# A change to a kernel

A Trainium2 kernel in raw Bass. Each change is traced through the code before it is run; then its result is given, and at the end why.

## The inputs

The reference program's inputs, by name, type and shape:

~~~text
L0_attn_inputs: float32 [4, 1024, 128]
L0_attn_nu_log: float32 [128]
L0_attn_theta_log: float32 [128]
L0_attn_B_re: float32 [128, 128]
L0_attn_B_im: float32 [128, 128]
L0_attn_C_re: float32 [128, 128]
L0_attn_C_im: float32 [128, 128]
L0_attn_D: float32 [128]
L0_attn_gamma_log: float32 [128]
L0_ffn_router_w: float32 [8, 128]
L0_ffn_router_b: float32 [8]
L0_ffn_w1: float32 [8, 1024, 128]
L0_ffn_b1: float32 [8, 1024]
L0_ffn_w2: float32 [8, 128, 512]
L0_ffn_b2: float32 [8, 128]
~~~

## The kernel

This version passes the check below. Parts that the changes do not touch are left out, as marked.

~~~python
from contextlib import ExitStack
from itertools import islice
import concourse.bass as bass
from concourse import mybir
FP32 = mybir.dt.float32
FP16 = mybir.dt.float16
I32 = mybir.dt.int32
ACT = mybir.ActivationFunctionType
ALU = mybir.AluOpType
AX = mybir.AxisListType.X
P = 128
BATCH, SEQ = 4, 1024
TOK = BATCH * SEQ
GT = SEQ // P
NE, HID, TOPK = 8, 512, 2
HB = HID // P
SLOT = 256
NTILE = TOPK * TOK // SLOT + NE - 1
REG = TOK + SLOT
ROWW = P + 2
WS = 16.0
OUTSIDE = 1 << 20
BIG = 3.0e38
TWO_PI = 6.283185307179586
PI = 3.14159274
LOG2_E, LN2_HIGH, LN2_LOW = 1.4426950408889634, 0.693359375, -2.12194440e-4
TWO_PI_PARTS = (6.28125, 0.0019350051879882812, 3.0199159819e-7)
EPS = 1e-5
BUFS = 4
LAG = 2
STEP = 4
METAS = 8
STAGED = 4
AHEAD_2 = 10
FIRST_PAUSE, SECOND_PAUSE = 6, 12
APART = 3
LATE = BATCH - 1
RANKED, LISTED = 5, 10
SEGS = BATCH * NE
WHOLE = [(TOPK * SEQ * (g + 1) - NE * (SLOT - 1) + SLOT - 1) // SLOT for g in range(BATCH - 1)]
FIRST_OF = [0] + WHOLE
KNOWN = WHOLE[LATE - 1]
NOWHERE = NE * NE * REG + NE - 1
HALF = SEQ // 2
CHUNK = 4
NC = SEQ // CHUNK
CQ = GT // CHUNK
TURNS = SEQ.bit_length() - 1
def macaron_block(nc, x, nu_log, theta_log, b_re, b_im, c_re_t, c_im_t, d_vec, gamma_log,
                  router_t, router_b, w1_t, b1_t, w2_t, b2, out):
    ctx = ExitStack()
    with ctx:
        def sb(name, shape, dt=FP32):
            return ctx.enter_context(nc.sbuf_tensor(name, shape, dt))
        def sem(name):
            return ctx.enter_context(nc.semaphore(name))
        rows_dram = [nc.dram_tensor(f"rows{f}", [NE * REG + SLOT, ROWW], FP32, kind="Internal").ap() for f in range(2)]
        y_dram = [nc.dram_tensor(f"y{f}", [TOPK * TOK, P], FP32, kind="Internal").ap() for f in range(2)]
# ... lines 59 to 70 left out
        before = sb("before", [P, P], FP16)
# ... lines 72 to 158 left out
        bank = [ctx.enter_context(nc.psum_tensor(f"bank{i}", [P, 512], FP32)) for i in range(8)]
# ... lines 160 to 175 left out
        s_tr = sem("s_tr")
        s_xnt = sem("s_xnt")
        s_hi = sem("s_hi")
        s_low = sem("s_low")
# ... lines 180 to 219 left out
        order = [("ffn", 0, g) for g in range(BATCH)]
        order += [("lru", 0, 0), ("lru", 0, 1)]
        for g in range(BATCH):
            order += [("ffn", 1, g)] + ([("lru", 0, g + 2)] if g + 2 < BATCH else [])
        number = {inst: n for n, inst in enumerate(order)}
        def xnt_of(n):
            kind, f, g = order[n]
            return g % 2 if kind == "lru" else 2
        def sent_before(f, tile):
            count = lambda n: (n - tile % STEP + STEP - 1) // STEP
            return f * count(NTILE) + count(tile)
        def rank_bank(g):
            return t_ps[0] if g == LATE else rank_ps
        def logit_bank(f, g):
            return t_ps[1] if (f, g) == (1, LATE) else logit_ps
        def count_bank(n):
            return t_ps[1] if n == 2 else count_ps
        def list_row(n):
            return t_ps[1][0:1, SEGS:SEGS + NTILE] if n == 2 else list_ps[0:1, 0:NTILE]
        def wait(eng, semaphore, value):
            if not (isinstance(value, int) and value <= 0):
                eng.wait_ge(semaphore, value)
        def expert_tiles(f, tile):
            for t in range(NTILE):
                tile(t, lambda u: f * NTILE + t + u, lambda u, each: each * sent_before(f, t + u))
# ... lines 245 to 269 left out
                def pad(e):
                    row0 = sp.value_load(pad_i[0:1, f, e:e + 1], min_val=0, max_val=NE * REG - SLOT)
                    sp.dma_start(rows_dram[f][bass.ds(row0, SLOT), :].rearrange("(p r) w -> p r w", r=2),
                                 padrow[:, :, :]).then_inc(s_pad, 16)
                def pad_end():
                    sp.dma_start(rows_dram[f][NE * REG:NE * REG + SLOT, :].rearrange("(p r) w -> p r w", r=2),
                                 padrow[:, :, :]).then_inc(s_pad, 16)
# ... lines 277 to 321 left out
        def _(pool):
# ... lines 323 to 338 left out
            def send_row(f, g, i):
                k, t = i // GT, i % GT
                if i == 0:
                    pool.wait_ge(s_slot, f * BATCH + g + 1)
                if i == GT:
                    pool.wait_ge(s_row, f * BATCH + g + 1)
                if i in (FIRST_PAUSE, SECOND_PAUSE) and g + 1 < (BATCH if f == 0 else LATE):
                    pool.wait_ge(s_logit if i == FIRST_PAUSE else s_rank, f * BATCH + g + 2)
                pool.indirect_dma_start(
                    out=rows_dram[f], out_offset=bass.IndirectOffsetOnAxis(ap=slot_i[:, k, f, g, t:t + 1], axis=0),
                    in_=rows[:, k, g, t, :], in_offset=None).then_inc(s_sent[g], 16)
            last_row = pool.to_reg(TOPK * TOK - 1)
            def apart(t, j, n):
                if t + APART < NTILE:
                    pool.wait_ge(s_up[j], n(APART + 1))
            def send_y(f, t, n):
                pool.wait_ge(s_yout, n(1))
                pool.sem_inc(s_ygo, 1)
                for r in range(2):
                    if r == 1:
                        apart(t, 0, n)
                    pool.indirect_dma_start(
                        out=y_dram[f],
                        out_offset=bass.IndirectOffsetOnAxis(ap=meta_i[:, t % METAS, r, 0:1], axis=0),
                        in_=yout[:, t % STEP, r, :], in_offset=None, bounds_check=last_row,
                        oob_is_err=False).then_inc(s_ysent[t % STEP], 16)
            for f in range(2):
                each = [(g, i) for g in range(BATCH) for i in range(TOPK * GT)]
                ahead = 2 * TOPK * GT + AHEAD_2
                for g, i in each[:ahead]:
                    send_row(f, g, i)
                later = iter(each[ahead:])
                def tile(t, n, dma):
                    send_y(f, t, n)
                    for j, (g, i) in enumerate(islice(later, 0 if f > 0 and t in (3, 4) else 2)):
                        apart(t, j + 1, n)
                        send_row(f, g, i)
                expert_tiles(f, tile)
        @block.scalar
        def _(act_e):
            def normalise(n):
                kind, f, g = order[n]
                act_e.wait_ge(s_rstd, n + 1)
                if n >= 2:
                    act_e.wait_ge(s_tr, 2 * (n - 1))
                    kind2, f2, g2 = order[n - 2]
                    if kind2 == "ffn":
                        act_e.wait_ge(s_low, f2 * BATCH + g2 + 1)
                for t in range(GT):
                    ins = nc.scalar.activation(xn[:, n % 2, t, :], xres[:, g, t, :], ACT.Identity,
                                               scale=rstd[:, n % 2, t:t + 1], bias=shift[:, n % 2, t:t + 1])
                    if t % 4 == 3:
                        ins.then_inc(s_xn, 1)
            def transposed(n):
                kind, f, g = order[n]
                if kind == "ffn" and f * BATCH + g > 0:
                    act_e.wait_ge(s_logit, f * BATCH + g)
                if kind == "lru" and g >= 2:
                    act_e.wait_ge(s_cx, 2 * (g - 1))
                for c in range(2):
                    act_e.wait_ge(s_tr, 2 * n + c + 1)
                    nc.scalar.copy(xnt[:, xnt_of(n), c * HALF:(c + 1) * HALF], t_ps[c][:, :]).then_inc(s_xnt, 1)
            def high_part(f, g):
                n = number["ffn", f, g]
                act_e.wait_ge(s_xn, 2 * n + 2)
                if f > 0:
                    act_e.wait_ge(s_sent[g], 16 * TOPK * GT)
                nc.scalar.copy(rows16[:, 0, g, :, 0:P], xn[:, n % 2, :, :]).then_inc(s_hi, 1)
            def rows_of(f, g):
                normalise(number["ffn", f, g])
                transposed(number["ffn", f, g])
                high_part(f, g)
            def table_for(function, n):
                nc.scalar.activation(unused[:, n:n + 1], ones8[:, 0:1], function)
            def second_row(f, g):
                act_e.wait_ge(s_low, f * BATCH + g + 1)
                nc.scalar.copy(rows16[:, 1, g, :, :], rows16[:, 0, g, :, :]).then_inc(s_row, 1)
            def exp_dif(f, g):
                q = f * BATCH + g
                act_e.wait_ge(s_dif, q + 1)
                nc.scalar.activation(edif[:, q % 2, :], dif[:, q % 2, :], ACT.Exp).then_inc(s_edif, 1)
            def weight_high(e):
                act_e.wait_ge(s_w[e % STAGED], 32 * (e // STAGED + 1))
                nc.scalar.mul(w1h[:, e * 2 * HID:(e + 1) * 2 * HID], wst[:, e % STAGED, 0:2 * HID], WS).then_inc(s_wh, 1)
                nc.scalar.mul(w2h[:, e * HB * P:(e + 1) * HB * P], wst[:, e % STAGED, 2 * HID:], WS).then_inc(s_wh, 1)
            act_e.wait_ge(s_ones, 1)
            table_for(ACT.Exp, 0)
            def second_bias():
                act_e.wait_ge(s_small, 16 * 10)
                nc.scalar.mul(b2b[:, 1, :], b2b[:, 0, :], WS * WS).then_inc(s_b2, 1)
                act_e.wait_ge(s_b2, 1)
                nc.scalar.copy(b2h[:, 0, 0:NE * P], b2b[:, 1, :]).then_inc(s_b2, 1)
                act_e.wait_ge(s_b2, 2)
                nc.scalar.mul(b2h[:, 1, 0:NE * P], b2h[:, 0, 0:NE * P], ident[0:2, 0:1]).then_inc(s_b2, 1)
            rows_of(0, 0)
            for g in range(BATCH):
                if g + 1 < BATCH:
                    normalise(number["ffn", 0, g + 1])
                    high_part(0, g + 1)
                    if g > 0:
                        weight_high(g - 1)
                    transposed(number["ffn", 0, g + 1])
                else:
                    second_bias()
                    for e in range(BATCH - 2, NE - 3):
                        weight_high(e)
                exp_dif(0, g)
                second_row(0, g)
            for e in range(NE - 3, NE):
                weight_high(e)
            def gates(t, j, n):
                act_e.wait_ge(s_up[j], n(1))
                nc.scalar.activation(gate[:, j, :], up_ps[j][:, 0:SLOT], ACT.Silu, scale=1.0 / WS,
                                     bias=bias[:, t % STEP, j:j + 1]).then_inc(s_gate[j], 1)
            def act_high(t, half, n):
                act_e.wait_ge(s_act[2 * half + 1], n(1))
                if half == 0:
                    wait(act_e, s_down, n(1 - BUFS))
                nc.scalar.copy(acth[:, t % BUFS, 2 * half:2 * half + 2, :],
                               act[:, 2 * half:2 * half + 2, :]).then_inc(s_acth[half], 1)
            def weighted(t, n, dma):
                act_e.wait_ge(s_meta[t % STEP], dma(STEP, 16))
                wait(act_e, s_ysent[t % STEP], dma(0, 32))
                act_e.wait_ge(s_down, n(1))
                for r in range(2):
                    ins = nc.scalar.mul(yout[:, t % STEP, r, :], y_ps[t % 2][:, r * P:(r + 1) * P],
                                        meta[:, t % METAS, r, 1:2])
                ins.then_inc(s_yout, 1)
            def tile(f, t, n, dma):
                act_e.wait_ge(s_bias[t % STEP], dma(STEP, 16))
                gates(t, 0, n)
                if t >= 1:
                    act_high(t - 1, 1, lambda u: n(u - 1))
                gates(t, 1, n)
                gates(t, 2, n)
                act_high(t, 0, n)
                gates(t, 3, n)
                if t >= LAG:
                    weighted(t - LAG, lambda u: n(u - LAG), lambda u, each: dma(u - LAG, each))
                if f > 0 and t == 0:
                    high_part(1, LATE)
                if f > 0 and t == 1:
                    transposed(number["ffn", 1, LATE])
                if f > 0 and t == 4:
                    second_row(1, LATE)
            for f in range(2):
                if f > 0:
                    table_for(ACT.Exp, 2)
                    for i in range(2):
                        act_e.wait_ge(s_btr, i + 1)
                        nc.scalar.copy(bt_pow[:, i, :, :].rearrange("p k d -> p (k d)"), y_ps[i][:, :]).then_inc(s_bt, 1)
                    act_e.wait_ge(s_btr, 3)
                    nc.scalar.copy(k_lag[:, :, :].rearrange("p k d -> p (k d)"), up_ps[3][:, :]).then_inc(s_bt, 1)
                    for g in range(2):
                        normalise(number["lru", 0, g])
                        transposed(number["lru", 0, g])
                    for g in range(LATE):
                        rows_of(1, g)
                        if g + 2 < BATCH:
                            normalise(number["lru", 0, g + 2])
                            transposed(number["lru", 0, g + 2])
                        exp_dif(1, g)
                        second_row(1, g)
                table_for(ACT.Silu, 1 + 2 * f)
                if f > 0:
                    normalise(number["ffn", 1, LATE])
                act_e.wait_ge(s_tab, f + 1)
                expert_tiles(f, lambda *tile_of: tile(f, *tile_of))
                act_high(NTILE - 1, 1, lambda u: f * NTILE + NTILE - 1 + u)
                for t in range(NTILE - LAG, NTILE):
                    weighted(t, lambda u: f * NTILE + t + u, lambda u, each: each * sent_before(f, t + u))
        @block.vector
        def _(dve):
            count = [0]
            def link(ins):
                count[0] += 1
                ins.then_inc(s_chain, 1)
                dve.wait_ge(s_chain, count[0])
            def linked(ins):
                count[0] += 1
                ins.then_inc(s_chain, 1)
                done = count[0]
                yield
                dve.wait_ge(s_chain, done)
            def together(*chains):
                chains = list(chains)
                while chains:
                    for chain in list(chains):
                        if next(chain, "ended") == "ended":
                            chains.remove(chain)
            V = nc.vector
            def over_e(a):
                return a.unsqueeze(2).to_broadcast([P, GT, NE])
            def over_t(a):
                return a.unsqueeze(1).to_broadcast([P, GT, NE])
            V.memset(ones8[:, :], 1.0).then_inc(s_ones, 1)
            V.memset(seen[:, :, 0, :], 0.0)
            link(V.memset(padrow[:, :, :], 0.0))
            link(V.memset(b2p[:, :], 0.0))
            link(V.memset(padrow[:, :, P:P + 1].bitcast(I32), OUTSIDE))
            V.memset(ones32[:, :], 1.0)
            V.memset(round_up[:, 0:BATCH - 1, :], 0.0)
            V.memset(round_up[:, BATCH - 1, :], float(SLOT - 1))
            V.memset(whole[:, 0, :], 0.0)
            V.memset(first[:, 0:1], 0.0)
            V.memset(behind[:, SEGS:], 0.0)
            V.memset(shift_of[:, 0:1], 0.0)
            V.memset(place[:, SEGS:], float(NOWHERE))
            dve.wait_ge(s_pool, 9)
            link(V.tensor_copy(rev_f[:, :], rev_i[:, :]))
            for g in range(BATCH):
                V.scalar_tensor_tensor(place[:, g * NE:(g + 1) * NE], rev_f[:, NE:2 * NE], float(NE), rev_f[:, 0:NE],
                                       ALU.mult, ALU.subtract)
            V.tensor_scalar(tile_row[:, :], rev_f[:, 2 * NE:], float(NE * SLOT), None, ALU.mult)
            for k in range(TOPK):
                for g in range(BATCH):
                    ins = V.tensor_copy(rows[:, k, g, :, P:P + 1].bitcast(I32),
                                        dest_i[:, k, g, :].unsqueeze(2))
            link(ins)
            def measure(n):
                kind, f, g = order[n]
                for t in range(GT):
                    ins = V.bn_stats(bn[:, t, :], xres[:, g, t, :])
                link(ins)
                for t in range(GT):
                    ins = V.bn_aggr(mv[:, n % 4, t, :], bn[:, t, :])
                link(ins)
            def scales(n, count):
                if n + count > 2:
                    dve.wait_ge(s_xn, 2 * (n + count - 2))
                of = slice(n % 2, n % 2 + count)
                seen_of = mv[:, n % 4:n % 4 + count, :, :]
                r, r_i, half_i = rstd[:, of, :], rstd[:, of, :].bitcast(I32), guess_i[:, of, :]
                v, square, minus_half_v = [newton[:, i, of, :] for i in range(3)]
                yield from linked(V.tensor_scalar(v, seen_of[:, :, :, 1], EPS, None, ALU.add))
                V.tensor_scalar(minus_half_v, v, -0.5, None, ALU.mult)
                yield from linked(V.tensor_scalar(half_i, v.bitcast(I32), 1, None, ALU.logical_shift_right))
                yield from linked(V.tensor_scalar(r_i, half_i, -1.0, float(0x5f3759df), ALU.mult, ALU.add))
                for _ in range(3):
                    yield from linked(V.tensor_tensor(square, r, r, ALU.mult))
                    yield from linked(V.tensor_tensor(square, square, minus_half_v, ALU.mult))
                    yield from linked(V.scalar_tensor_tensor(r, square, 1.5, r, ALU.add, ALU.mult))
                V.scalar_tensor_tensor(shift[:, of, :], seen_of[:, :, :, 0], -1.0, r, ALU.mult, ALU.mult)\
                    .then_inc(s_rstd, count)
            def statistics(n):
                measure(n)
                together(scales(n, 1))
            def row_parts(f, g):
                n = number["ffn", f, g]
                dve.wait_ge(s_hi, f * BATCH + g + 1)
                V.tensor_tensor(rows16[:, 0, g, :, P:2 * P], xn[:, n % 2, :, :], rows16[:, 0, g, :, 0:P],
                                ALU.subtract).then_inc(s_low, 1)
            def pick(o, m):
                yield from linked(V.tensor_reduce(m[:, :], lg[:, :, :], AX, ALU.max))
                yield from linked(V.tensor_tensor(tmp8[:, :, :], lg[:, :, :], over_e(m[:, :]), ALU.is_ge))
                yield from linked(V.tensor_tensor(tmp8[:, :, :], tmp8[:, :, :], over_t(rev_f[:, 0:NE]), ALU.mult))
                yield from linked(V.tensor_reduce(rr[:, :], tmp8[:, :, :], AX, ALU.max))
                yield from linked(V.tensor_tensor(o[:, :, :], tmp8[:, :, :], over_e(rr[:, :]), ALU.is_equal))
            def choose(f, g):
                q = f * BATCH + g
                dve.wait_ge(s_logit, q + 1)
                yield from linked(V.tensor_tensor(lg[:, :, :], logit_bank(f, g)[:, 0:GT * NE].rearrange("p (t e) -> p t e", e=NE),
                                     over_t(rbb[:, :]), ALU.add))
                yield from pick(oh1, m1)
                yield from linked(V.scalar_tensor_tensor(lg[:, :, :].rearrange("p t e -> p (t e)"),
                                            oh1[:, :, :].rearrange("p t e -> p (t e)"), -BIG,
                                            lg[:, :, :].rearrange("p t e -> p (t e)"), ALU.mult, ALU.add))
                yield from pick(oh2, m2)
                V.tensor_tensor(dif[:, q % 2, :], m2[:, :], m1[:, :], ALU.subtract).then_inc(s_dif, 1)
                V.tensor_tensor(oh[:, q % 2, :, :], oh1[:, :, :], oh2[:, :, :], ALU.add).then_inc(s_oh, 1)
                dve.wait_ge(s_oh, q + 1)
                yield from linked(V.tensor_reduce(seen1[:, :], oh[:, q % 2, :, :].rearrange("p t e -> p e t"), AX, ALU.add))
                V.tensor_tensor(seen[:, f, g + 1, :], seen[:, f, g, :], seen1[:, :], ALU.add).then_inc(s_lg, 1)
            def row_weights(f, g):
                q = f * BATCH + g
                if (f, g) == (1, LATE):
                    yield from exponential(edif[:, q % 2, :], dif[:, q % 2, :], GT)
                else:
                    dve.wait_ge(s_edif, q + 1)
                yield from linked(V.tensor_scalar(den[:, :], edif[:, q % 2, :], 1.0, 2.0 * WS * WS, ALU.add, ALU.mult))
                yield from linked(V.reciprocal(wk[:, 0, :], den[:, :]))
                yield from linked(V.tensor_tensor(wk[:, 1, :], wk[:, 0, :], edif[:, q % 2, :], ALU.mult))
                for k in range(TOPK):
                    ins = V.tensor_copy(rows[:, k, g, :, P + 1:P + 2], wk[:, k, :].unsqueeze(2))
                yield from linked(ins)
            def slots(f, g):
                q = f * BATCH + g
                dve.wait_ge(s_rank, q + 1)
                yield from linked(V.tensor_tensor(slotf[:, :, :],
                                                  rank_bank(g)[:, 0:GT * NE].rearrange("p (t e) -> p t e", e=NE),
                                                  over_t(rev_f[:, NE:2 * NE]), ALU.add))
                for k, o in enumerate((oh1, oh2)):
                    ins = V.tensor_tensor(at_slot[:, k, :, :], slotf[:, :, :], o[:, :, :], ALU.mult)
                yield from linked(ins)
                for k in range(TOPK):
                    ins = V.tensor_reduce(slot1[:, k, :], at_slot[:, k, :, :], AX, ALU.add)
                yield from linked(ins)
                for k in range(TOPK):
                    ins = V.tensor_copy(slot_i[:, k, f, g, :], slot1[:, k, :])
                ins.then_inc(s_slot, 1)
            def weights_and_slots(f, g):
                together(row_weights(f, g), slots(f, g))
            def tile_table(n, seqs):
                dve.wait_ge(s_cnt, n + 1)
                segs = seqs * NE
                ends = segs + (1 if seqs == BATCH else 0)
                counts = count_bank(n)[:, 0:segs].rearrange("p (g e) -> p g e", e=NE)
                numbers = count_i[:, 0:seqs, :]
# ... lines 647 to 665 left out
            def tile_list(n, f, lo, hi):
                dve.wait_ge(s_listed, n + 1)
                yield from linked(V.tensor_copy(entry_i[:, lo:hi], list_row(n)[:, lo:hi]))
                V.tensor_scalar(tex_i[:, f, lo:hi], entry_i[:, lo:hi], NE - 1, None, ALU.bitwise_and)
                V.tensor_scalar(toff_i[:, f, lo:hi], entry_i[:, lo:hi], NE.bit_length() - 1, None,
                                ALU.logical_shift_right).then_inc(s_tab, 1)
            def weight_low(e):
                for i, (hi, lo, a, b) in enumerate(((w1h, w1l, 0, 2 * HID), (w2h, w2l, 2 * HID, 2 * HID + HB * P))):
                    w = b - a
                    dve.wait_ge(s_wh, 2 * e + i + 1)
                    V.scalar_tensor_tensor(lo[:, e * w:(e + 1) * w], wst[:, e % STAGED, a:b], WS, hi[:, e * w:(e + 1) * w],
                                           ALU.mult, ALU.subtract).then_inc(s_wl, 1)
# ... lines 678 to 699 left out
            def recurrence_tables():
# ... lines 701 to 720 left out
                for i in range(2, 18):
                    factorial *= i
                    by_power[(i + 1) % 2].insert(0, (-1.0 if (i // 2) % 2 else 1.0) / factorial)
                of_sine, of_cosine = by_power
                pair = ((sine, of_sine), (cosine, of_cosine))
# ... lines 726 to 782 left out
            def add_outputs(f, g):
                n = f * BATCH + g
                for k in range(TOPK):
                    dve.wait_ge(s_yin[n % 2][k], 16 * (n // 2 + 1))
                    ins = V.tensor_tensor(xres[:, g, :, :], xres[:, g, :, :], yin[:, n % 2, k, :, :], ALU.add)
                    if k < TOPK - 1:
                        link(ins)
                ins.then_inc(s_x1, 1)
                if f == 0:
                    dve.wait_ge(s_x1, n + 1)
# ... lines 793 to 814 left out
            def add_recurrence(g):
                for c in range(2):
                    dve.wait_ge(s_cx, 2 * g + c + 1)
                    sl = xres[:, g, 4 * c:4 * c + 4, :].rearrange("p t d -> p (t d)")
                    ins = V.tensor_tensor(sl, sl, y_ps[c][:, :], ALU.add)
                ins.then_inc(s_x2, 1)
                dve.wait_ge(s_x2, g + 1)
            def measured(n):
                kind, f, g = order[n]
                dve.wait_ge(s_xin[g], 32)
                for t in range(GT):
                    ins = V.bn_stats(bn[:, t, :], xres[:, g, t, :])
                    if t < GT - 1:
                        yield
                yield from linked(ins)
                for t in range(GT):
                    ins = V.bn_aggr(mv[:, n % 4, t, :], bn[:, t, :])
                    if t < GT - 1:
                        yield
                yield from linked(ins)
            together(measured(0))
            together(scales(0, 1))
            together(measured(1))
            together(scales(1, 1), measured(2))
            dve.wait_ge(s_route, 16 * 2)
            row_parts(0, 0)
            together(measured(3))
            together(choose(0, 0), scales(2, 1))
            weights_and_slots(0, 0)
            row_parts(0, 1)
            together(choose(0, 1), scales(3, 1))
            weights_and_slots(0, 1)
            weight_low(0)
            row_parts(0, 2)
            together(choose(0, 2))
            weight_low(1)
            weights_and_slots(0, 2)
            row_parts(0, 3)
            together(choose(0, 3))
            together(tile_table(0, BATCH))
            weight_low(2)
            together(tile_list(0, 0, 0, NTILE))
            dve.wait_ge(s_small, 16 * 10)
            V.tensor_scalar(b1g[:, :, HB:2 * HB], b1g[:, :, HB:2 * HB], WS, None, ALU.mult).then_inc(s_b1u, 1)
            dve.wait_ge(s_b2, 3)
            link(V.tensor_tensor(b2b[:, 0, :], b2b[:, 1, :], b2h[:, 0, 0:NE * P], ALU.subtract))
            V.scalar_tensor_tensor(b2p[0:2, :], b2b[:, 0, :], ident[0:2, 1:2], b2h[:, 1, 0:NE * P],
                                   ALU.mult, ALU.add).then_inc(s_b2, 1)
            for e in range(3, NE):
                weight_low(e)
            tables, late = recurrence_tables(), None
            def late_sequence():
                row_parts(1, LATE)
                yield 6
                yield from choose(1, LATE)
                yield
                weights, places = row_weights(1, LATE), slots(1, LATE)
                for chain in (weights, places):
                    yield from chain
                yield from tile_table(2, BATCH)
                yield 99
                yield from tile_list(2, 1, KNOWN, NTILE)
            def background(work, budget):
                while budget > 0:
                    budget -= next(work, budget) or 2
            def activate(t, j, n):
                wait(dve, s_actl[j // 2], n(0))
                dve.wait_ge(s_gate[j], n(1))
                V.scalar_tensor_tensor(act[:, j, :], up_ps[j][:, SLOT:], bias[:, t % STEP, HB + j:HB + j + 1],
                                       gate[:, j, :], ALU.add, ALU.mult).then_inc(s_act[j], 1)
            def act_low(t, half, n):
                dve.wait_ge(s_acth[half], n(1))
                h2 = slice(2 * half, 2 * half + 2)
                V.tensor_tensor(actl[:, t % BUFS, h2, :], act[:, h2, :], acth[:, t % BUFS, h2, :],
                                ALU.subtract).then_inc(s_actl[half], 1)
            def tile(f, t, n, dma):
                activate(t, 0, n)
                if t >= 1:
                    act_low(t - 1, 1, lambda u: n(u - 1))
                activate(t, 1, n)
                if f == 0 and t > 0:
                    background(tables, 4)
                if f > 0 and t > 2:
                    background(late, 8)
                activate(t, 2, n)
                act_low(t, 0, n)
                activate(t, 3, n)
                if f == 0 and t > 0:
                    background(tables, 4)
                if f > 0 and t > 2:
                    background(late, 8)
                if f == 0 and t == 0:
                    weights_and_slots(0, LATE)
            for f in range(2):
                if f > 0:
                    for g in range(2):
                        add_outputs(0, g)
                        statistics(number["lru", 0, g])
                    add_outputs(0, 2)
                    measure(number["lru", 0, 2])
                    recurrence(0)
                    add_outputs(0, 3)
                    measure(number["lru", 0, 3])
                    for g in range(BATCH):
                        ffn = number["ffn", 1, g]
                        add_recurrence(g)
                        measure(ffn)
                        scale = scales(ffn, 2 if g + 2 < BATCH else 1)
                        if 0 < g < BATCH - 1:
                            together(scale, row_weights(1, g - 1), slots(1, g - 1))
                        else:
                            together(scale)
                        if g + 1 < BATCH:
                            recurrence(g + 1)
                        if g < LATE:
                            row_parts(1, g)
                            together(choose(1, g))
                        if g == LATE - 1:
                            together(tile_table(1, LATE), row_weights(1, g), slots(1, g))
                            together(tile_list(1, 1, 0, KNOWN))
                if f > 0:
                    late = late_sequence()
                expert_tiles(f, lambda *tile_of: tile(f, *tile_of))
                act_low(NTILE - 1, 1, lambda u: f * NTILE + NTILE - 1 + u)
                for _ in late if f > 0 else tables:
                    pass
            for g in range(BATCH):
                add_outputs(1, g)
        @block.tensor
        def _(pe):
            T = nc.tensor
            def transpose_rows(n):
                for c in range(2):
                    pe.wait_ge(s_xn, 2 * n + c + 1)
                    if n >= 1:
                        pe.wait_ge(s_xnt, 2 * (n - 1) + c + 1)
                    for j in range(4):
                        ins = T.transpose(t_ps[c][:, j * P:(j + 1) * P], xn[:, n % 2, 4 * c + j, :], ident[:, :])
                    ins.then_inc(s_tr, 1)
            def logits(f, g):
                n, q = number["ffn", f, g], f * BATCH + g
                pe.wait_ge(s_xnt, 2 * n + 2)
                if q >= 1:
                    pe.wait_ge(s_oh, q)
                for t in range(GT):
                    ins = T.matmul(logit_bank(f, g)[:, t * NE:(t + 1) * NE], xnt[:, 2, t * P:(t + 1) * P], rwt[:, :],
                                   start=True, stop=True)
                ins.then_inc(s_logit, 1)
            def rank(f, g):
                q = f * BATCH + g
                pe.wait_ge(s_oh, q + 1)
                n = {(0, LATE): 0, (1, LATE - 1): 1, (1, LATE): 2}.get((f, g))
                if n is not None:
                    pe.wait_ge(s_lg, q + 1)
                    T.matmul(count_bank(n)[:, 0:(g + 1) * NE], ones16[:, :],
                             seen[:, f, 1:g + 2, :].rearrange("p g e -> p (g e)"),
                             start=True, stop=True).then_inc(s_cnt, 1)
                if q >= 1:
                    pe.wait_ge(s_slot, q)
                ranks = rank_bank(g)[:, 0:GT * NE].rearrange("p (t e) -> p t e", e=NE)
                T.matmul(ranks, before[:, :], oh[:, q % 2, :, :], start=True, stop=False)
                for t in range(GT - 1):
                    m = GT - 1 - t
                    T.matmul(ranks[:, t + 1:, :], ones16[:, :],
                             oh[:, q % 2, t, :].unsqueeze(1).to_broadcast([P, m, NE]), start=False, stop=False)
                T.matmul(ranks, ones16[:, :], seen[:, f, g, :].unsqueeze(1).to_broadcast([P, GT, NE]),
                         start=False, stop=True).then_inc(s_rank, 1)
            def tile_row_of(n):
                pe.wait_ge(s_entry, n + 1)
                T.matmul(list_row(n), entry[:, :], ident[:, 0:NTILE], start=True, stop=True).then_inc(s_listed, 1)
            pe.wait_ge(s_pool, 9)
            transpose_rows(0)
            pe.wait_ge(s_route, 16 * 2)
            for g in range(BATCH):
                logits(0, g)
                if g + 1 < BATCH:
                    transpose_rows(g + 1)
                rank(0, g)
            tile_row_of(0)
            def lru_matrices():
                pe.wait_ge(s_bpow, 1)
                pe.wait_ge(s_yout, NTILE)
                for i in range(2):
                    for k in range(CHUNK):
                        ins = T.transpose(y_ps[i][:, k * P:(k + 1) * P], b_pow[:, i, k, :], ident[:, :])
                    ins.then_inc(s_btr, 1)
                for k in range(CHUNK):
                    o = up_ps[3][:, k * P:(k + 1) * P]
                    if k == 0:
                        T.matmul(o, ident[:, :], diag_d[:, :], start=True, stop=False)
                    T.matmul(o, b_pow[:, 0, 0, :], c_pow[:, 0, k, :], start=(k > 0), stop=False)
                    ins = T.matmul(o, b_pow[:, 1, 0, :], c_pow[:, 1, k, :], start=False, stop=True)
                ins.then_inc(s_btr, 1)
            def bu(g):
                n = number["lru", 0, g]
                pe.wait_ge(s_xnt, 2 * n + 2)
                if g > 0:
                    pe.wait_ge(s_bud, g)
                tokens = xnt[:, xnt_of(n), :].rearrange("d (q j p) -> d j q p", q=CQ, j=CHUNK)
                for i in range(2):
                    for j in range(CHUNK):
                        ins = T.matmul(up_ps[i][:, 0:NC], bt_pow[:, i, CHUNK - 1 - j, :], tokens[:, j, :, :],
                                       start=(j == 0), stop=(j == CHUNK - 1))
                ins.then_inc(s_bu, 1)
            def cx(g, from_tokens):
                if from_tokens and g > 0:
                    pe.wait_ge(s_x2, g)
                if not from_tokens:
                    pe.wait_ge(s_prod, g + 1)
                for q in range(CQ):
                    for j in range(CHUNK):
                        o = y_ps[q][:, j * P:(j + 1) * P]
                        if from_tokens:
                            for i in range(j + 1):
                                t = q * CHUNK + i
                                T.matmul(o, xnt[:, g % 2, t * P:(t + 1) * P], k_lag[:, j - i, :],
                                         start=(j == 0 and i == 0), stop=False)
                        else:
                            for i in range(2):
                                ins = T.matmul(o, states[:, g % 2, i, q:q + CQ * (P - 1) + 1:CQ],
                                               c_pow[:, i, j + 1, :], start=False,
                                               stop=(j == CHUNK - 1 and i == 1))
                    if not from_tokens:
                        ins.then_inc(s_cx, 1)
            def expert_of(f, t):
                return nc.values_load(tex_i[0:1, f, t:t + 1], engines=[mybir.EngineType.PE], min_val=0,
                                      max_val=NE - 1,
                                      skip_runtime_bounds_check_because="VectorE made the table's experts: "
                                      "0 .. NE, and at most NE - 1")
            def up(e_reg, t, j, n):
                for half in range(2):
                    at = pe.snap(e_reg * (2 * HID) + (half * HID + j * P))
                    if half == 0:
                        wait(pe, s_act[j], n(0))
                    o = up_ps[j][:, half * SLOT:(half + 1) * SLOT]
                    T.matmul(o, w1h[:, bass.ds(at, P)], xt_t[:, t % STEP, 0, :], start=True, stop=False)
                    T.matmul(o, w1h[:, bass.ds(at, P)], xt_t[:, t % STEP, 1, :], start=False, stop=False)
                    ins = T.matmul(o, w1l[:, bass.ds(at, P)], xt_t[:, t % STEP, 0, :], start=False, stop=True)
                ins.then_inc(s_up[j], 1)
            def down(e_reg, t, c, n):
                if c == 0:
                    wait(pe, s_yout, n(-1))
                if c % 2 == 0:
                    pe.wait_ge(s_actl[c // 2], n(1))
                if c == 0:
                    bias_at = pe.snap(e_reg * P)
                    for r in range(2):
                        T.matmul(y_ps[t % 2][:, r * P:(r + 1) * P], ones16[:, :], b2p[:, bass.ds(bias_at, P)],
                                 start=(r == 0), stop=False)
                at = pe.snap(e_reg * (HB * P) + c * P)
                for r in range(2):
                    o = y_ps[t % 2][:, r * P:(r + 1) * P]
                    rs = slice(r * P, (r + 1) * P)
                    T.matmul(o, acth[:, t % BUFS, c, rs], w2h[:, bass.ds(at, P)], start=False, stop=False)
                    T.matmul(o, acth[:, t % BUFS, c, rs], w2l[:, bass.ds(at, P)], start=False, stop=False)
                    ins = T.matmul(o, actl[:, t % BUFS, c, rs], w2h[:, bass.ds(at, P)], start=False,
                                   stop=(c == HB - 1 and r == 1))
                if c == HB - 1:
                    ins.then_inc(s_down, 1)
            for f in range(2):
                b = f * NTILE
                if f > 0:
                    lru_matrices()
                    transpose_rows(number["lru", 0, 0])
                    pe.wait_ge(s_bt, 2)
                    bu(0)
                    transpose_rows(number["lru", 0, 1])
                    pe.wait_ge(s_bt, 3)
                    cx(0, True)
                    cx(0, False)
                    for g in range(BATCH):
                        if g + 1 < BATCH:
                            bu(g + 1)
                            cx(g + 1, True)
                        if g < LATE:
                            transpose_rows(number["ffn", 1, g])
                            logits(1, g)
                        if g + 2 < BATCH:
                            transpose_rows(number["lru", 0, g + 2])
                        if g + 1 < BATCH:
                            cx(g + 1, False)
                        if g < LATE:
                            rank(1, g)
                    tile_row_of(1)
                else:
                    pe.wait_ge(s_wl, 2 * NE)
                    pe.wait_ge(s_b2, 4)
                pe.wait_ge(s_tab, f + 1)
                expert = {0: expert_of(f, 0)}
                for t in range(NTILE + LAG):
                    if t < NTILE:
                        pe.wait_ge(s_xt[t % STEP], 16 * sent_before(f, t + STEP))
                    for j in range(HB):
                        if t < NTILE:
                            up(expert[t], t, j, lambda u: b + t + u)
                        if j == 1 and t + 1 < NTILE:
                            if f > 0 and t + 1 == KNOWN:
                                pe.wait_ge(s_tab, 3)
                            expert[t + 1] = expert_of(f, t + 1)
                        if t >= LAG:
                            down(expert[t - LAG], t - LAG, j, lambda u: b + t - LAG + u)
                    if f > 0 and t == 0:
                        transpose_rows(number["ffn", 1, LATE])
                    if f > 0 and t == 2:
                        logits(1, LATE)
                    if f > 0 and t == RANKED:
                        rank(1, LATE)
                    if f > 0 and t == LISTED:
                        tile_row_of(2)
def _laid_out(inputs):
    import numpy as np
    a = {k.replace("L0_", ""): np.asarray(v) for k, v in inputs.items()}
    col = lambda v: v.reshape(P, 1)
    row = lambda v: v.reshape(-1)
    return [
        ("x", a["attn_inputs"]), ("nu_log", col(a["attn_nu_log"])), ("theta_log", col(a["attn_theta_log"])),
        ("b_re", a["attn_B_re"]), ("b_im", a["attn_B_im"]),
        ("c_re_t", a["attn_C_re"].T), ("c_im_t", a["attn_C_im"].T),
        ("d_vec", col(a["attn_D"])), ("gamma_log", col(a["attn_gamma_log"])),
        ("router_t", a["ffn_router_w"].T), ("router_b", row(a["ffn_router_b"])),
        ("w1_t", a["ffn_w1"].transpose(2, 0, 1)),
        ("b1_t", a["ffn_b1"].reshape(NE, 2 * HB, P).transpose(2, 0, 1)),
        ("w2_t", a["ffn_w2"].reshape(NE, P, HB, P).transpose(3, 0, 2, 1).reshape(P, NE, HB * P)),
        ("b2", row(a["ffn_b2"])),
    ]
def kernel(**inputs):
    import numpy as np
    import concourse.bacc as bacc
    from concourse import mybir as mb
    from concourse.bass_utils import run_bass_kernel_spmd
    nc = bacc.Bacc("TRN2", target_bir_lowering=False, num_devices=1)
    arrays, args = {}, []
    for name, a in _laid_out(inputs):
        a = np.ascontiguousarray(a)
        arrays[f"in_{name}"] = a
        args.append(nc.dram_tensor(f"in_{name}", a.shape, mb.dt.from_np(a.dtype), kind="ExternalInput").ap())
    args.append(nc.dram_tensor("out_0", (BATCH, SEQ, P), mb.dt.float32, kind="ExternalOutput").ap())
    macaron_block(nc, *args)
    result = run_bass_kernel_spmd(nc, [arrays], core_ids=[0])
    return result.results[0]["out_0"]
~~~

## The check

Each version is built for the chip and then run in the instruction-level simulator with its race detector on. The run must end, and the outputs must be finite and agree with the reference within bounds. A version can fail by a data race, a semaphore race, a deadlock, NaN or inf, wrong values, a read of memory that it has not written, or a refusal by the build. The simulator fills memory that was never written with NaN and refuses most reads of bytes that still belong to an earlier tile.

## Change 1, to the kernel above

~~~diff
--- before.py
+++ after.py
@@ -496,9 +496,10 @@
                         rows_of(1, g)
                         if g + 2 < BATCH:
                             normalise(number["lru", 0, g + 2])
-                            transposed(number["lru", 0, g + 2])
                         exp_dif(1, g)
                         second_row(1, g)
+                        if g + 2 < BATCH:
+                            transposed(number["lru", 0, g + 2])
                 table_for(ACT.Silu, 1 + 2 * f)
                 if f > 0:
                     normalise(number["ffn", 1, LATE])
@@ -953,10 +954,13 @@
                     ins.then_inc(s_tr, 1)
             def logits(f, g):
                 n, q = number["ffn", f, g], f * BATCH + g
-                pe.wait_ge(s_xnt, 2 * n + 2)
                 if q >= 1:
                     pe.wait_ge(s_oh, q)
                 for t in range(GT):
+                    if t == 0:
+                        pe.wait_ge(s_xnt, 2 * n + (2 if (f, g) == (1, LATE) else 1))
+                    if t == GT // 2:
+                        pe.wait_ge(s_xnt, 2 * n + 2)
                     ins = T.matmul(logit_bank(f, g)[:, t * NE:(t + 1) * NE], xnt[:, 2, t * P:(t + 1) * P], rwt[:, :],
                                    start=True, stop=True)
                 ins.then_inc(s_logit, 1)
@@ -1089,12 +1093,12 @@
                         if g < LATE:
                             transpose_rows(number["ffn", 1, g])
                             logits(1, g)
-                        if g + 2 < BATCH:
-                            transpose_rows(number["lru", 0, g + 2])
                         if g + 1 < BATCH:
                             cx(g + 1, False)
                         if g < LATE:
                             rank(1, g)
+                        if g + 2 < BATCH:
+                            transpose_rows(number["lru", 0, g + 2])
                     tile_row_of(1)
                 else:
                     pe.wait_ge(s_wl, 2 * NE)
~~~

### Trace

1. Hunks in diff order.
 - Hunk 1 (ScalarE, f=1, g=0..2): `transposed(number["lru", 0, g + 2])` moves behind `exp_dif(1, g)` and `second_row(1, g)`. It touches t_ps, xnt[0/1], s_tr, s_cx, s_xnt, s_edif and s_row.
 - Hunk 2 (PE, `logits`): the s_oh wait now comes first. The s_xnt wait is split into 2n+1 at t=0 (2n+2 for (1, LATE)) and 2n+2 at t=4. It touches xnt[2] and the logit bank.
 - Hunk 3 (PE, f=1): `transpose_rows(lru g+2)` moves behind `cx(g+1, False)` and `rank(1, g)`. It touches t_ps, s_tr, y_ps, rank_ps, s_prod, s_oh and s_slot.

2. Numbering from `order`: ffn0 is 0..3, lru0=4, lru1=5, ffn1/0=6, lru2=7, ffn1/1=8, lru3=9, ffn1/2=10, ffn1/3=11. Both moved calls keep the sequence 6, 7, 8, 9, 10 on their own engine, so the meanings of s_tr and s_xnt counts are unchanged. Each is incremented by one engine.

3. Do the early logits read unwritten tokens? `transposed` copies half c to `c * HALF:(c + 1) * HALF`, HALF=512, incrementing per half. t=0..3 reads columns 0..511, and t=3 ends at 512. Value 2n+1 covers them; for n=6 that is 13. t=4 begins at 512 and waits 14. The regions match. The last `s_logit` increment follows t=7, so `act_e.wait_ge(s_logit, f * BATCH + g)` still protects xnt[2] from overwrite.

4. Can logits now hit a bank ScalarE still reads? During the second copy ScalarE reads t_ps[1]. `logit_bank` returns t_ps[1] only for (1, LATE), and that case keeps 2n+2 = 24 at t=0. Others use logit_ps, whose definition is left out. Eight banks hold t_ps (2), up_ps (4) and y_ps (2) if none alias, and the explicit exception for t_ps[1] implies logit_ps lies elsewhere. The DVE read of the previous logits is closed by `pe.wait_ge(s_oh, q)`. The full xnt wait carried no additional DVE event: both DVE-related waits in `transposed` precede its first half.

5. Does the first round of the moved code deadlock, g=0? PE: bu(1), cx(1,True), transpose 6, logits(1,0), cx(1,False) waiting s_prod 2, rank(1,0) waiting s_oh 5 and s_slot 4, transpose 7. DVE: add_recurrence(0), scales(6, 2) giving s_rstd 8, recurrence(1), row_parts(1,0), choose(1,0). The recurrence body is left out; its PE input bu(1) is issued already. ScalarE: normalise 6, transposed 6, high_part, normalise 7 (s_tr ≥ 12, already met), exp_dif waiting s_dif 5, second_row waiting s_low 5, transposed 7. choose needs only logits, which precede the moved work. rank gets s_oh from choose, then transpose 7 has s_xn 15/16 and s_xnt 13/14. Everything advances.

6. Middle trip, g=1. PE bu(2) waits s_xnt 16, from transposed 7, whose s_cx ≥ 2 came with cx(0). cx(2,True) waits s_x2 2, from add_recurrence(1), which needs cx(1,False), already issued. DVE runs scales(8,2), needing s_xn 16 from normalise 7: normalise was not moved, so it precedes exp_dif. The joined row_weights(1,0) and slots(1,0) wait s_edif 5 and s_rank 5; both come from the previous round. recurrence(2) then finds bu(2). logits(1,1), cx(2,False), rank(1,1) with s_slot 5, and transpose 9 follow. normalise 9 waits s_tr 16, earlier in the PE queue.

7. Last trip with the move is g=1 (g+2=3). At g=2, bu(3) waits s_xnt 20 from transposed 9, after exp_dif(1,1) and second_row(1,1). choose(1,1) and row_parts(1,1) come before DVE's g=2 work, so there is no cycle. normalise 11 waits s_tr 20, satisfied by transpose 9.

8. Are buffers reused too soon? xnt[0] rewritten by lru2 needs bu(0) and cx(0) finished: `act_e.wait_ge(s_cx, 2 * (g - 1))` gives 2, or 4 for lru3. t_ps[c] for transpose 8 waits s_xnt 15/16. xn slot 0 for n=8 waits s_tr 14 and s_low 5. rstd slots rewritten by scales(8,2) wait s_xn 16.

9. Does moving transposes break open accumulations? cx True then False fills y_ps; only logits now lie between them. rank still follows cx(False), and the relative order of logits, cx and rank is unchanged. Transposes write only t_ps, which rank(1, g<LATE) does not use.

10. Forecast. The riskiest new access is PE reading the first half of xnt[2] while ScalarE writes the second; the 2n+1 wait at t=0 and 2n+2 at t=4 close it. The circular-wait candidates all unwind. The left-out recurrence and bank assignments leave modest doubt. The version should pass.

Verdict before the run: it passes the check (chance of passing: 88 in 100).

### Result

The version passed the check. It also gave the right result on a Trainium2 chip.

## Why change 1 passed

A near version failed with a data race:

~~~text
PsumBankConflict: PSUM bank conflict (core 0): PE WRITE(bank7) and the earlier Activation READ(bank7) both use PSUM bank 7, partitions 0-31, and nothing orders them: the earlier instruction is Activation instruction #491 and engine PE is only synchronized with Activation instructions through #490.
Prior Instruction I-5373 : ACT TensorCopy wait:S[s_tr]>=24 out=[dt.float32@xnt_set+2560:[[3072, 128], [1, 512]]] in=[dt.float32@bank7_set:[[512, 128], [1, 512]]]  update:S[s_xnt]++1
[cut]
~~~

From that version to this one:

~~~diff
--- before.py
+++ after.py
@@ -958,6 +958,8 @@
                     pe.wait_ge(s_oh, q)
                 for t in range(GT):
-                    if t % (GT // 2) == 0:
-                        pe.wait_ge(s_xnt, 2 * n + 1 + t // (GT // 2))
+                    if t == 0:
+                        pe.wait_ge(s_xnt, 2 * n + (2 if (f, g) == (1, LATE) else 1))
+                    if t == GT // 2:
+                        pe.wait_ge(s_xnt, 2 * n + 2)
                     ins = T.matmul(logit_bank(f, g)[:, t * NE:(t + 1) * NE], xnt[:, 2, t * P:(t + 1) * P], rwt[:, :],
                                    start=True, stop=True)
~~~

The easiest place to break is `logits(1, LATE)`, because `logit_bank` returns `t_ps[1]` there, the bank from which ScalarE copies the second half in `transposed`. With n = 11 the passing version waits at t = 0 for `2 * n + (2 if (f, g) == (1, LATE) else 1)`, which is 24, so both ScalarE copies have finished before PE writes the bank.

The near version waited for `2 * n + 1 + t // (GT // 2)`, which is 23 at t = 0. Its message names the copy with `wait:S[s_tr]>=24` and output `xnt_set+2560`. That is 2·1024 + 512, the second half of `xnt[:, 2]`, read from bank 7. PE wrote bank 7 with nothing ordering it after that copy. The wait for 24 before t = 4 came too late.

The message states the deciding rule: two engines on one PSUM bank and partitions must be ordered. The Trainium skill's page on PSUM agrees: TensorE writing and ScalarE reading one bank and quadrant collide, even at different addresses.

In the kernel before the change, `pe.wait_ge(s_xnt, 2 * n + 2)` ahead of the loop gave this protection. For the other sequences, value 2n+1 covers columns 0..511, all that t = 0..3 read. The moved transposes keep the order 6, 7, 8, 9, 10 on both engines.

The trace in hindsight. Step 4 decided it: the 24 wait at t = 0 for `(1, LATE)`. Step 4 also says "both DVE-related waits in `transposed` precede its first half", which is false: that function waits on `s_logit`, `s_cx` and `s_tr`, all incremented by PE. Step 9's "only logits now lie between them" is false: `transpose_rows(number["ffn", 1, g])` lies there too, writing `t_ps`.

Step 4 inferred the place of `logit_ps` from left-out definitions, and steps 5 and 6 leaned on the left-out `recurrence`; step 9's claim about `rank` banks rests on left-out definitions too. The result settles these doubts for the version run: no bank conflict and no deadlock in the simulator, and a right result on the chip.

To carry over. When a full wait before PE work is split into per-half waits, check the destination PSUM bank as well as the source halves: if another engine still reads that bank and quadrant for the later half, the first write must be ordered after that read, here by the full count.
